# A change to a kernel

A Trainium2 kernel in raw Bass. Each change is traced through the code before it is run; then its result is given, and at the end why.

## The inputs

The reference program's inputs, by name, type and shape:

~~~text
x: float32 [2, 1024, 256]
ctx_1024: float32 [2, 154, 256]
mask_BxS2_bf1: bool [2, 154]
mask_Bx1xSxS2_if1: int32 [2, 1, 1024, 154]
L0_attn_W_DKV: float32 [256, 64]
L0_attn_W_UK: float32 [64, 256]
L0_attn_W_UV: float32 [64, 256]
L0_attn_W_UQ: float32 [256, 256]
L0_attn_W_O: float32 [256, 256]
L0_xattn_gm: float32 [256]
L0_xattn_bm: float32 [256]
L0_xattn_gl: float32 [256]
L0_xattn_bl: float32 [256]
L0_xattn_Wq: float32 [256, 1024]
L0_xattn_Wk: float32 [256, 1024]
L0_xattn_Wv: float32 [256, 1024]
L0_xattn_Wo: float32 [1024, 256]
L0_ffn_router_w: float32 [256, 8]
L0_ffn_router_b: float32 [8]
L0_ffn_expert_w: float32 [8, 256, 256]
L0_ffn_expert_b: float32 [8, 256]
L1_attn_Wqkv: float32 [768, 256]
L1_attn_bqkv: float32 [768]
L1_attn_Wproj: float32 [256, 256]
L1_attn_bproj: float32 [256]
L1_xattn_Wq: float32 [256, 256]
L1_xattn_bq: float32 [256]
L1_xattn_Wk: float32 [256, 256]
L1_xattn_bk: float32 [256]
L1_xattn_Wv: float32 [256, 256]
L1_xattn_bv: float32 [256]
L1_xattn_Wo: float32 [256, 256]
L1_xattn_bo: float32 [256]
L1_ffn_w_gate: int32 [768, 256]
L1_ffn_w_up: int32 [768, 256]
L1_ffn_w_down: int32 [256, 768]
L2_attn_in_proj_w: float32 [256, 1024]
L2_attn_conv_w: float32 [512, 4]
L2_attn_conv_b: float32 [512]
L2_attn_x_proj_w: float32 [512, 48]
L2_attn_dt_proj_w: float32 [16, 512]
L2_attn_dt_proj_b: float32 [512]
L2_attn_A_log: float32 [512, 16]
L2_attn_D: float32 [512]
L2_attn_out_proj_w: float32 [512, 256]
L2_attn_ln_g: float32 [256]
L2_attn_ln_b: float32 [256]
L2_attn_ff_w1: float32 [256, 1024]
L2_attn_ff_b1: float32 [1024]
L2_attn_ff_w2: float32 [1024, 256]
L2_attn_ff_b2: float32 [256]
L2_xattn_w_sim: float32 [768]
L2_xattn_b_sim: float32 [1]
L2_xattn_W_qv: float32 [1024, 256]
L2_xattn_b_qv: float32 [256]
L2_ffn_ln1_w: float32 [256]
L2_ffn_ln2_w: float32 [256]
L2_ffn_wq: float32 [256, 256]
L2_ffn_wk: float32 [256, 256]
L2_ffn_wv: float32 [256, 256]
L2_ffn_wo: float32 [256, 256]
L2_ffn_gate_w: float32 [8, 256]
L2_ffn_w1: float32 [8, 512, 256]
L2_ffn_w2: float32 [8, 256, 512]
L2_ffn_w3: float32 [8, 512, 256]
L3_attn_W_DQ: float32 [128, 16]
L3_attn_W_UQ: float32 [16, 128]
L3_attn_W_DKV: float32 [256, 16]
L3_attn_W_UKV: float32 [32, 256]
L3_attn_W_QR: float32 [64, 16]
L3_attn_W_KR: float32 [64, 16]
L3_attn_W_O: float32 [16, 16]
L3_attn_q_norm_w: float32 [16]
L3_attn_k_norm_w: float32 [16]
L3_xattn_Wq: float32 [256, 256]
L3_xattn_Wk: float32 [256, 256]
L3_xattn_Wv: float32 [256, 256]
L3_xattn_Wo: float32 [256, 256]
L3_xattn_bo: float32 [256]
L3_ffn_wq: float32 [256, 256]
L3_ffn_bq: float32 [256]
L3_ffn_wk: float32 [256, 256]
L3_ffn_bk: float32 [256]
L3_ffn_wv: float32 [256, 256]
L3_ffn_bv: float32 [256]
L3_ffn_wo: float32 [256, 256]
L3_ffn_bo: float32 [256]
L3_ffn_ln1_g: float32 [256]
L3_ffn_ln1_b: float32 [256]
L3_ffn_ln2_g: float32 [256]
L3_ffn_ln2_b: float32 [256]
L3_ffn_wr: float32 [256, 8]
L3_ffn_w1: float32 [8, 256, 1024]
L3_ffn_b1: float32 [8, 1024]
L3_ffn_w2: float32 [8, 1024, 256]
L3_ffn_b2: float32 [8, 256]
~~~

## The kernel

This version passes the check below. Parts that the changes do not touch are left out, as marked.

~~~python
from contextlib import ExitStack
import numpy as np
import concourse.bass as bass
from concourse import mybir
F32 = mybir.dt.float32
# ... lines 6 to 11 stand in the diff
NEG = -1e30
BIG = 1e30
S = 1024
NT = 16
KC = 154
D = 256
QH = 96
QM = 98
class Lane:
    def __init__(self, sem):
        self.sem = sem
        self.items = []
        self.count = 0
        self.seen = {}
    def after(self, toks):
        for sem, value in toks:
            if self.seen.get(sem.name, 0) < value:
                self.seen[sem.name] = value
                self.items.append(waiter(sem, value))
    def put(self, fn, toks=(), inc=True):
        self.after(toks)
        if inc:
            self.count += 1
            self.items.append(counted(fn, self.sem))
        else:
            self.items.append(fn)
        return (self.sem, self.count)
# ... lines 39 to 41 left out
def waiter(sem, value):
    return lambda e: e.wait_ge(sem, value)
def counted(fn, sem):
    return lambda e: fn(e).then_inc(sem, 1)
def bc(ap, shape):
    return ap.broadcast_to(list(shape))
def build(nc, ins, out, phases):
    ctx = ExitStack()
    with ctx:
        def sem(name):
            return ctx.enter_context(nc.semaphore(name))
        pe = Lane(sem("s_pe"))
        ac = Lane(sem("s_act"))
        dv = Lane(sem("s_dve"))
        gp = Lane(sem("s_pool"))
# ... lines 57 to 68 stand in the diff
                return ap
            names = "abcd"[:len(dims)]
            return ap.rearrange(f"p ({' '.join(names)}) -> p {' '.join(names)}",
                                **{k: v for k, v in zip(names, dims)})
        class Heap:
            def __init__(self, lo, hi):
                self.lo, self.hi, self.at = lo, hi, lo
            def take(self, dims, dt=F32, p0=0, p1=128):
                n = int(np.prod(dims))
                words = n if dt in (F32, I32) else (n + 1) // 2
                off = self.at
                self.at += words
                assert self.at <= self.hi, (self.at, self.hi)
                return view(off, dims, dt, p0, p1)
            def clear(self):
                self.at = self.lo
# ... lines 85 to 91 stand in the diff
        ident = consts[:, 0:128]
        anti = consts[:, 128:256]
        rep16 = consts[0:16, 256:384]
        maskS_f = consts[:, 384:512]
        maskT_f = consts[:, 512:640]
# ... lines 97 to 103 left out
        ones = fixed.take([128])
        identb = fixed.take([128], BF16)
        maskS = fixed.take([128], BF16)
        maskT = fixed.take([128], BF16)
        def mm(o, l, r, start, stop, w=(), inc=False, tile=None):
            if tile is None:
                return pe.put(lambda e: e.matmul(o, l, r, start=start, stop=stop), w, inc)
            return pe.put(lambda e: e.matmul(o, l, r, start=start, stop=stop, tile_position=tile), w, inc)
        def tr(o, i, idn, w=(), inc=False):
            return pe.put(lambda e: e.transpose(o, i, idn), w, inc)
        def act(o, i, f, w=(), bias=None, scale=None, acc=None):
            kw = {}
            if bias is not None:
                kw["bias"] = bias
            if scale is not None:
                kw["scale"] = scale
            if acc is not None:
                kw["accum_out"] = acc
            return ac.put(lambda e: e.activation(o, i, f, **kw), w)
        def tt(q, o, a, b, op, w=()):
            return q.put(lambda e: e.tensor_tensor(o, a, b, op), w)
        def ts(q, o, a, s1, s2, op0, op1, w=()):
            if op1 is None:
                return q.put(lambda e: e.tensor_scalar(o, a, s1, None, op0), w)
            return q.put(lambda e: e.tensor_scalar(o, a, s1, s2, op0, op1), w)
        def stt(o, a, s, b, op0, op1, w=()):
            return dv.put(lambda e: e.scalar_tensor_tensor(out=o, in0=a, scalar=s, in1=b, op0=op0, op1=op1), w)
        def red(o, a, op, w=(), neg=False):
# ... lines 132 to 137 stand in the diff
            return q.put(lambda e: e.tensor_copy(o, i), w)
        def fill(q, o, v, w=()):
            return q.put(lambda e: e.memset(o, v), w)
        def recip(o, i, w=()):
            return dv.put(lambda e: e.reciprocal(o, i), w)
# ... lines 143 to 151 left out
        pf = {b: [] for b in range(8)}
        turn = [0]
        def evac_lane():
            turn[0] += 1
            return ac if turn[0] % 2 else dv
        class Load:
            def __init__(self, name):
                self.sem = sem(name)
                self.n = 0
# ... lines 161 to 194 left out
        def stats(src, n, heap, eps, rows=128, w=()):
            st = heap.take([n, 6])
# ... lines 197 to 211 left out
        def normalise(dst, src, mv, rs, i, rows=128, w=()):
            return ts(dv, dst, src, mv[0:rows, i, 0:1], rs[0:rows, i:i + 1], ALU.subtract, ALU.mult, w)
        def normalised(dst, src, heap, eps, w=()):
            st = heap.take([NT, 6])
# ... lines 216 to 220 left out
            def root(g):
# ... lines 222 to 225 left out
                s_ = slice(4 * g, 4 * g + 4)
                t = ts(dv, sd[:, s_], mv[:, s_, 1], eps, None, ALU.add, None, [t2])
                roots[g] = act(sd[:, s_], sd[:, s_], ACT.Sqrt, [t])
            def scale(g):
                s_ = slice(4 * g, 4 * g + 4)
# ... lines 231 to 276 left out
        def rms_T(src, wcol, eps, keep=None):
# ... lines 278 to 283 left out
            last = [(), ()]
# ... lines 285 to 297 left out
        def add_proj(dst, lhs, nchunks, rhs, bias=None, tiles=range(NT), w=(), banks=range(8)):
# ... lines 299 to 301 left out
            for g in range(0, len(tiles), 2):
                b = banks[n % len(banks)]
                n += 1
                for k in range(2):
                    i = tiles[g + k]
                    o = PS[:, b, 256 * k:256 * k + 256]
                    for c in range(nchunks):
                        last = (c == nchunks - 1) and bias is None
                        t = mm(o, lhs(c, i), rhs(c), c == 0, last, pf[b], inc=(last and k == 1))
                    if bias is not None:
                        t = mm(o, ones[0:1, 0:128], bias, False, True, (), inc=(k == 1))
                i = tiles[g]
                v = dst[:, i:i + 2, :]
                t = tt(dv, v, PS[:, b, :].rearrange("p (k c) -> p k c", k=2), v, ALU.add, [t])
                pf[b] = [t]
# ... lines 317 to 324 stand in the diff
                self.nk = (KV + 127) // 128
                self.vE = [scr.take([self.nk, 152]) for _ in range(2)]
                self.vh = [v[:, :, 0:136].rearrange("p t (h e) -> p t h e", e=17) for v in self.vE]
                self.P = [scr.take([2, 512]) for _ in range(2)]
                self.O = scr.take([NT, D])
                self.ST = [scr.take([2, 8, 112], BF16) for _ in range(3)]
                self.R = [scr.take([2, 8, 16]) for _ in range(3)]
                self.A = [scr.take([2, 8, 16]) for _ in range(3)]
                self.Oc = scr.take([512])
                self.Mst = scr.take([4, 4, 32], BF16)
                self.m2 = scr.take([4, 4, 2])
                self.nm = scr.take([4, 4])
                self.ri = scr.take([4, 4, 1])
                for v in self.vE:
                    fill(gp, v, 0.0)
                for v in self.ST:
                    fill(gp, v, 0.0)
                fill(gp, self.Mst, 0.0)
                g = gp.now
                full, part = KV // 128, KV % 128
                for v in self.vh:
                    fill(gp, v[:, 0:full, :, 16:17], 1.0, [g])
                    if part:
                        fill(gp, v[0:part, full, :, 16:17], 1.0, [g])
                for v in self.ST:
                    fill(gp, v[:, 1, :, QH:QM], 1.0, [g])
                self.ready0 = gp.now
                self.st_free = [[], [], []]
                self.r_free = [[], [], []]
                self.banks = [0, 1, 2, 3, 4, 5, 7]
                self.n_bank = 0
                self.seg_free = [[], []]
                self.seg_ready = [[], []]
                self.p_free = [[], []]
                self.n_prep = 0
            def prep(self, s):
                b, hh, par = s // 2, s % 2, s % 2
# ... lines 362 to 368 left out
                for t, rows, hq, hk in work:
                    st = {}
# ... lines 371 to 380 left out
            def split(self, b, hh, par, t, rows, hq, hk, st):
# ... lines 382 to 385 left out
                ps = PS[0:rows, bank, :]
                tok = self.qkv(b, hh, t, rows, hq, hk, ps, pf[bank])
                lo, hi = (0 if hq else 1), (2 if hk else 1)
# ... lines 389 to 391 left out
                if self.bias is not None:
                    bs = self.bias[0:rows, hh]
                    if hk:
                        rd.append(tt(dv, self.vh[par][0:rows, t, :, 0:16], ps[:, 256:384].rearrange("p (h d) -> p h d", h=8),
                                     bs[:, 256:384].rearrange("p (h d) -> p h d", h=8), ALU.add, [tok] + self.seg_free[par]))
                        self.seg_ready[par].append(rd[-1])
                    ta = tt(dv, a[0:rows, lo:hi], ps[:, 128 * lo:128 * hi].rearrange("p (z h d) -> p z h d", h=8, d=16),
                            bs[:, 128 * lo:128 * hi].rearrange("p (z h d) -> p z h d", h=8, d=16), ALU.add, w)
                    rd.append(ta)
                elif hk:
                    rd.append(act(self.vh[par][0:rows, t, :, 0:16], ps[:, 256:384].rearrange("p (h d) -> p h d", h=8),
                                  ACT.Copy, [tok] + self.seg_free[par]))
                    self.seg_ready[par].append(rd[-1])
                if self.post is not None:
                    dv.after(rd)
# ... lines 407 to 413 stand in the diff
                    v = ST[0:rows, z, :, 0:96].rearrange("p h (j d) -> p h j d", d=16)
                    if len(js) == 1:
                        return v[:, :, js[0], :]
                    step = js[1] - js[0]
                    return v[:, :, js[0]:js[-1] + 1:step, :]
                def dup(v, n):
                    return bc(v[0:rows].unsqueeze(2), [rows, 8, n, 16])
                done = []
                w = [ta] + self.st_free[x]
                if hq:
                    done.append(act(slots(0, [0, 1, 2]), dup(a[:, 0], 3), ACT.Copy, w))
                if hk:
                    done.append(act(slots(1, [0, 3]), dup(a[:, 1], 2), ACT.Copy, w))
                    done.append(act(slots(1, [5]), a[0:rows, 1], ACT.Copy, w))
                first = ST[0:rows, lo:hi, :, 0:16]
                t1 = tt(dv, R[0:rows, lo:hi], a[0:rows, lo:hi], first, ALU.subtract, done + self.r_free[x])
                if hq:
                    t2 = cp(dv, slots(0, [3, 4]), dup(R[:, 0], 2), [t1])
# ... lines 432 to 441 left out
            def turn(self, par, t, rows, z, st):
                bank = self.bank()
                x = st["x"]
                pb = PS[:, bank, :].bitcast(BF16).rearrange("p (h n) -> p h n", h=8)
# ... lines 446 to 454 left out
            def max_pieces(self, s, g, qb, u):
                par = s % 2
                qS, kS = self.qS[par], self.kS[par]
                b = s // 2
                pieces = []
                KV = self.KV
                st = {}
                if KV == S:
                    nh = (qb + 1) if self.causal else 2
                    for qt in range(4):
                        for j in range(4):
                            def piece(qt=qt, j=j):
                                h = 4 * g + j
                                q0 = 512 * qb + 128 * qt
                                for half in range(nh):
                                    bank = self.bank()
                                    n = 512
                                    diag = False
                                    if self.causal and half == nh - 1:
                                        n = 128 * (qt + 1)
                                        diag = True
                                    o = PS[:, bank, 0:n]
                                    tok = mm(o, qS[0:QH, h, q0:q0 + 128], kS[0:QH, h, 512 * half:512 * half + n],
                                             True, not diag, pf[bank] + self.seg_ready[par], inc=not diag)
                                    if diag:
                                        tok = mm(PS[:, bank, n - 128:n], identb, maskS, False, True, (), inc=True)
                                    e = red(self.m2[:, qt, j, half:half + 1], o, ALU.max, [tok] + st.get("w", []))
                                    pf[bank] = [e]
                            pieces.append(piece)
                else:
                    nh = 1
                    for qt in range(4):
                        for jj in range(2):
                            def piece(qt=qt, jj=jj):
                                bank = self.bank()
# ... lines 490 to 501 stand in the diff
                def fin1():
                    t = dv.now
                    if nh == 2:
                        t = red(self.nm, self.m2, ALU.max, [t], neg=True)
                    else:
                        t = ts(dv, self.nm, self.m2[:, :, :, 0], -1.0, None, ALU.mult, None, [t])
                    t = cp(dv, self.Mst[:, :, :, 0], self.nm, [t] + st_m["free"])
                    t = tt(dv, self.Mst[:, :, :, 1], self.nm, self.Mst[:, :, :, 0], ALU.subtract, [t])
                    st["m"] = t
                def fin2():
                    bank = self.bank()
                    pb = PS[:, bank, :].bitcast(BF16)
                    for qt in range(4):
                        tok = tr(pb[:, 128 * qt:128 * qt + 128], self.Mst[:, qt].rearrange("p j r -> p (j r)"), identb,
                                 [st["m"]] + pf[bank], inc=(qt == 3))
                    st_m["free"] = [tok]
                    es = []
                    for j in range(4):
                        es.append(cp(dv, qS[QH:QM, 4 * g + j, 512 * qb:512 * qb + 512], pb[32 * j:32 * j + 2, 0:512],
# ... lines 521 to 527 left out
            def exp_unit(self, s, g, qb, u, side):
                par, b, hh = s % 2, s // 2, s % 2
                qS, kS, vE = self.qS[par], self.kS[par], self.vE[par]
                nk = 4 * (qb + 1) if self.causal else self.nk
                q0 = 512 * qb
                steps = [(t, jj) for t in range(nk) for jj in range(2)]
                pend = None
                mw = self.m_ready[u]
                def pv(item):
                    t, jj, rows, lo, par2, tok = item
                    for k in range(2):
                        j = 2 * jj + k
                        x = mm(PS[32 * j:32 * j + 32, 6, lo:512], vE[:, t, 17 * (4 * g + j):17 * (4 * g + j) + 32],
                               self.P[par2][:, k, lo:512], t == 0, t == nk - 1, [tok] + (pf[6] if t == 0 else []),
# ... lines 542 to 544 left out
                last = None
                for n, (t, jj) in enumerate(steps):
                    rows = min(128, self.KV - 128 * t)
                    lo = 0
                    diag = self.causal and t >= 4 * qb
                    if diag:
                        lo = 128 * (t - 4 * qb)
                    pr = n % 2
                    for k in range(2):
# ... lines 554 to 566 stand in the diff
                    side()
                    if pend is not None:
                        pv(pend)
                    pend = (t, jj, rows, lo, pr, e)
                    side()
                last = pv(pend)
                w = cp(ac, self.Oc, PS[:, 6, :], [last] + self.oc_free)
                pf[6] = [w]
                def finish():
                    bank = self.bank()
                    for qt in range(4):
                        tok = tr(PS[:, bank, 128 * qt:128 * qt + 128], self.Oc[:, 128 * qt:128 * qt + 128], ident,
                                 [w] + pf[bank], inc=(qt == 3))
# ... lines 580 to 582 left out
                    i0 = 8 * b + 4 * qb
# ... lines 584 to 588 left out
            def run(self):
# ... lines 590 to 601 left out
                for u, (s, g, qb) in enumerate(units):
# ... lines 603 to 627 left out
                    at = [0, 0]
# ... lines 629 to 662 left out
        def plain_qkv(wq, wtok):
            def f(b, hh, t, rows, hq, hk, ps, w):
                pe.after([wtok])
                r0 = b * S + 128 * t
                tok = None
                if hq and hk:
                    src, lo, hi = (lambda c: XNT[:, c, r0:r0 + 128]), 0, 384
                elif hq:
                    src, lo, hi = (lambda c: XNT[:, c, r0:r0 + 128]), 0, 128
                else:
                    k0 = KC * b + 128 * t
                    src, lo, hi = (lambda c: ctxT[:, c, k0:k0 + rows]), 128, 384
                for c in range(2):
                    tok = mm(ps[:, lo:hi], src(c), wq(c, hh, lo, hi), c == 0, c == 1, w, inc=(c == 1))
                return tok
            return f
        def w_seg(wap):
            v = wap.rearrange("p (c s n) -> p c s n", c=2, s=2)
            return lambda c, hh, lo, hi: v[:, c, hh, lo:hi]
# ... lines 682 to 684 left out
        W = {}
# ... lines 686 to 688 left out
        def phase_0():
            w, wt = W[0]
# ... lines 691 to 696 left out
            def qkv(b, hh, t, rows, hq, hk, ps, w):
# ... lines 698 to 701 left out
            att = Attention(S, True, qkv)
            layer_norm_T(keep=att.O)
            pe.after([wt])
            for k in range(4):
                for c in range(2):
                    t = mm(PS[0:64, k, :], dkv[:, c, :], XNT[:, c, 512 * k:512 * k + 512], c == 0, c == 1, pf[k], inc=(c == 1))
                t = cp(evac_lane(), ckv[0:64, 512 * k:512 * k + 512], PS[0:64, k, :], [t])
                pf[k] = [t]
            barrier()
            att.run()
            out_proj(att, wo, None, X, wt)
        def load_1():
            WA.clear()
            WB[1].clear()
            W[1] = [load_w(WA, "pk1"), load_w(WB[1], "pk1o"), (scr_mask(), None)]
        def scr_mask():
            return None
        def phase_1():
            (wa, ta), (wb, tb), _ = W[1]
            wq = wa[:, 0:2048].rearrange("p (c n) -> p c n", c=2)
            wk = wa[:, 2048:4096].rearrange("p (c n) -> p c n", c=2)
            wv = wa[:, 4096:6144].rearrange("p (c n) -> p c n", c=2)
            g = wa[:, 6144:6152].rearrange("p (z c) -> p z c", z=4)
            wo = wb[:, 0:2048].rearrange("p (k n) -> p k n", k=8)
            for q in lanes:
# ... lines 727 to 748 stand in the diff
                lm.add(ct[:, 2 * b, :], ins["ctx"][b, 0:128, :])
                lm.add(ct[0:26, 2 * b + 1, :], ins["ctx"][b, 128:154, :])
            dv.after([lm.ready])
            ts(dv, mk[0:1, 0:308], m8, -1.0, -NEG, ALU.add, ALU.mult)
            for b in range(2):
                for z in range(2):
                    rows = 128 if z == 0 else 26
                    i = 2 * b + z
                    mv, rs = stats(lambda _, i=i, rows=rows: ct[0:rows, i, :], 1, scr, 1e-5, rows=rows)
                    t = normalise(ct[0:rows, i, :], ct[0:rows, i, :], mv, rs, 0, rows)
                    for c in range(2):
                        p = tr(PS[:, i, 128 * c:128 * c + rows], ct[0:rows, i, 128 * c:128 * c + 128], ident[0:rows, 0:rows],
                               [t] + pf[i], inc=(c == 1))
                    for c in range(2):
                        t = ts(dv, fT[:, c, KC * b + 128 * z:KC * b + 128 * z + rows], PS[:, i, 128 * c:128 * c + rows],
                               g[:, 2, c:c + 1], g[:, 3, c:c + 1], ALU.mult, ALU.add, [p])
                    pf[i] = [t]
# ... lines 766 to 776 stand in the diff
            fill(gp, vE[0:26, 9, :, 64:65], 1.0, [gp.now])
            fill(gp, Mst, 0.0, [gp.now])
            barrier()
            def kvsrc(b, t, c):
                if t < 8:
                    return XNT[:, c, b * S + 128 * t:b * S + 128 * t + 128]
# ... lines 783 to 789 stand in the diff
                for hd in hds:
                    hd["q"] = [[], []]
                    hd["k"] = [[], [], []]
                for z, k in ((0, 0), (1, 0), (1, 1), (1, 2), (0, 1)):
                    def piece(z=z, k=k):
                        n = 512 if k < 2 else KC
# ... lines 796 to 826 stand in the diff
                def fin1():
                    t = red(nm, m2, ALU.max, [dv.now], neg=True)
                    hd["m"] = cp(dv, Mst[:, :, 64], nm, [t] + st["mst"])
                pcs.append(fin1)
                es = []
                for k in range(2):
# ... lines 833 to 839 stand in the diff
                        hd["rdy"] = es + [x for v in hd["q"] + hd["k"] for x in v]
                    pcs.append(fin2)
                return pcs
            def v_half(b, hh, w):
                for t in range(10):
# ... lines 845 to 849 left out
                    e = cp(evac_lane(), vE[0:rows, t, :, 0:64], PS[0:rows, bank, :].rearrange("p (h d) -> p h d", h=8), [tok] + w)
# ... lines 851 to 853 left out
            def exp_head(h, y, hd, side):
                hl = h % 8
                steps = [(qb, pr) for qb in range(2) for pr in range(5)]
                pend = []
                late = []
                def pv():
                    qb, pr, px, toks = pend.pop(0)
                    for k in range(2):
                        t = 2 * pr + k
                        tok = mm(PS[0:65, 6, :], vE[:, t, hl, :], P[px][:, k, :], t == 0, t == 9,
                                 toks + v_rdy + (pf[6] if t == 0 else []), inc=(k == 1))
                    st["p"][px] = [tok]
                    if pr == 4:
                        w = cp(ac, Oc[0:65, :], PS[0:65, 6, :], [tok] + st["oc"])
                        pf[6] = [w]
                        def finish():
                            for j in range(4):
                                tok = tr(PS[:, 7, 128 * j:128 * j + 65], Oc[0:65, 128 * j:128 * j + 128], ident[0:65, 0:65],
                                         [w] + pf[7], inc=(j == 3))
                            st["oc"] = [tok]
                            v4 = PS[:, 7, :].rearrange("p (t d) -> p t d", t=4)
                            r = recip(ri, v4[:, :, 64:65], [tok, dv.now])
                            e = tt(dv, O[:, 4 * qb:4 * qb + 4, 64 * hl:64 * hl + 64], v4[:, :, 0:64], bc(ri, [128, 4, 64]),
                                   ALU.mult, [r] + st["o_free"])
                            pf[7] = [e]
                        late.append(finish)
                for n, (qb, pr) in enumerate(steps):
                    px = n % 2
# ... lines 882 to 889 stand in the diff
                        e = [act(P[px][:, 0, :], PS[:, 2 * px, :], ACT.Exp, [tok] + st["p"][px], scale=0.125),
                             act(P[px][0:26, 1, :], PS[0:26, 2 * px + 1, :], ACT.Exp, [], scale=0.125)]
                    pf[2 * px] = e
                    pf[2 * px + 1] = e
# ... lines 894 to 896 left out
                    pend.append((qb, pr, px, e))
# ... lines 898 to 900 left out
                st["free"][y] = [pe.now]
# ... lines 902 to 908 left out
            for n, (b, h) in enumerate(order):
# ... lines 910 to 924 left out
                if fin is not None:
                    nxt = nxt[:2] + [fin] + nxt[2:]
                at = [0]
                def side(i, of, nxt=nxt, at=at):
                    while at[0] < min(len(nxt), -(-(i + 1) * len(nxt) // (of - 1))):
                        nxt[at[0]]()
                        at[0] += 1
                fin = exp_head(h, n % 4, hds[n], side)
# ... lines 933 to 939 stand in the diff
                        if i < 8:
                            x = i % 2
                            for c in range(4):
                                tok = tr(PS[:, 4 + x, 128 * c:128 * c + 128], O[:, i, 128 * c:128 * c + 128], ident,
                                         pf[4 + x] + [odone], inc=(c == 3))
                            e = cp(ac, OT[:, x], PS[:, 4 + x, :].rearrange("p (c n) -> p c n", c=4), [tok] + ot_free[x])
                            pf[4 + x] = [e]
                            ev[i] = e
                        if i > 0:
                            k = i - 1
                            bk = 6 + k % 2
                            for c in range(4):
                                tok = mm(PS[:, bk, 0:256], OT[:, k % 2, c, :], wo[:, 4 * hh + c, :], c == 0, c == 3, pf[bk] + [ev[k]], inc=(c == 3))
                            ot_free[k % 2] = [tok]
                            xv = X[:, 8 * b + k, :]
# ... lines 955 to 960 stand in the diff
            s = heap.take([NT])
            r = heap.take([NT])
            t = red(mx, l, ALU.max, w)
            t = tt(dv, p, l, bc(mx.unsqueeze(2), [128, NT, 8]), ALU.subtract, [t])
# ... lines 965 to 968 left out
        def first_max(l, heap, w=()):
# ... lines 970 to 973 left out
            t = tt(dv, sc, l, bc(mx.unsqueeze(2), [128, NT, 8]), ALU.is_equal, [t])
            t = tt(dv, sc, sc, bc(rev.unsqueeze(1), [128, NT, 8]), ALU.mult, [t])
            t = red(mx, sc, ALU.max, [t])
            t = tt(dv, oh, sc, bc(mx.unsqueeze(2), [128, NT, 8]), ALU.is_equal, [t])
# ... lines 978 to 992 left out
        def phase_2():
            w, wt = W[2]
# ... lines 995 to 1023 left out
            last = dv.now
            n = 0
            for i in range(NT):
                for e2 in range(4):
# ... lines 1028 to 1032 left out
                    for k in range(2):
                        t2 = stt(X[:, i, :], PS[:, b, 256 * k:256 * k + 256], G[:, i, 2 * e2 + k:2 * e2 + k + 1], X[:, i, :],
                                 ALU.mult, ALU.add, [t, last])
                        last = t2
# ... lines 1037 to 1040 left out
        def phase_3():
            w, wt = W[3]
# ... lines 1043 to 1059 left out
            for i in range(8):
                x = i % 2
                ts_ = []
                for b in range(2):
                    for z in range(2):
                        bank = 4 * x + 2 * b + z
                        lo, hi = (0, 512) if z == 0 else (512, 768)
# ... lines 1067 to 1094 left out
        def phase_4():
            w, wt = W[4]
# ... lines 1097 to 1101 left out
            att = Attention(KC, False, plain_qkv(wq, wt), bias=rows[:, 0:768].rearrange("p (s n) -> p s n", s=2))
# ... lines 1103 to 1111 left out
        def phase_5():
            wi, wt = W[5]
# ... lines 1114 to 1177 left out
        def phase_6():
            WA.clear()
            wa, ta = load_w(WA, "pk6")
            wb, tb = W[6][0]
            at = [0]
# ... lines 1183 to 1220 left out
            hl = scr.take([16, 4])
# ... lines 1222 to 1266 left out
            def pre_b(sq, ready, free, between=None):
# ... lines 1268 to 1273 left out
                for half in range(2):
                    s_ = slice(512 * half, 512 * half + 512)
                    e = cp(ac, dbl[0:16, s_], PS[0:16, 4 + half, :], [p] + free)
                    ee.append(e)
                for half in range(2):
                    s_ = slice(512 * half, 512 * half + 512)
# ... lines 1280 to 1478 left out
        def phase_7():
# ... lines 1480 to 1496 left out
            rr = scr.take([308])
# ... lines 1498 to 1586 left out
        def phase_8():
            w, wt = W[8]
# ... lines 1589 to 1600 left out
            att = Attention(S, False, plain_qkv(w_seg(w[:, 0:1536]), wt))
# ... lines 1602 to 1644 left out
            ta = red(m1, l, ALU.max, [t])
            tb = red(m2, lm, ALU.max, [t])
# ... lines 1647 to 1738 left out
        def phase_9():
            w, wt = W[9]
# ... lines 1741 to 1752 left out
            def qkv(b, hh, t, rows, hq, hk, ps, w):
                r0 = b * S + 128 * t
                return mm(ps[:, 0:512], XNT[:, hh, r0:r0 + 128], flat[:, 0:512], True, True, w, inc=True)
            def post(b, hh, t, ps, w, a):
                t1 = tt(dv, a.rearrange("p z h d -> p (z h) d"), ps[:, 0:256].rearrange("p (h d) -> p h d", d=16),
# ... lines 1758 to 1761 left out
            att = Attention(S, True, qkv, post=post)
# ... lines 1763 to 1769 left out
            t1 = cp(dv, sm[0:16, 0:64], PS[0:16, 0, 0:64], [p])
# ... lines 1771 to 1792 left out
            att.run()
            barrier()
            to_T(lambda i, c: att.O[:, i, 128 * c:128 * c + 128], lambda c, k: XNT[:, c, 512 * k:512 * k + 512], 2, lambda i: [])
# ... lines 1796 to 1804 left out
                pf[bk] = [t]
        def load_10():
            WB[0].clear()
            W[10] = load_w(WB[0], "pk10")
# ... lines 1809 to 1840 stand in the diff
            att.run()
            out_proj(att, w_rows(w[:, 1536:2048]), None, X, wt)
        def load_11():
            WB[1].clear()
            W[11] = load_w(WB[1], "pk11")
        def phase_11():
            w, wt = W[11]
            WA.clear()
            H = WA.take([NT, D])
# ... lines 1850 to 1855 left out
            att = Attention(S, False, plain_qkv(w_seg(w[:, 0:1536]), wt), bias=row[:, 0:768].rearrange("p (s n) -> p s n", s=2))
            for q in lanes:
                q.after([wt, ld.ready])
# ... lines 1859 to 1946 left out
            def down(item):
                e, w2, b2, hr = item
# ... lines 1949 to 1969 left out
            for e in range(8):
# ... lines 1971 to 1974 left out
                b2 = ring[y][:, 4104:4360]
# ... lines 1976 to 2004 left out
        def places(ohs, heap, t):
# ... lines 2006 to 2012 left out
            for z, oh in enumerate(ohs):
                f = oh.rearrange("p i e -> p (i e)")
                p1 = mm(PS[:, 2 * z + 1, 0:128], upper, f, True, True, [t] + pf[2 * z + 1], inc=True)
                p2 = mm(PS[:, 2 * z + 2, 0:128], ones, f, True, True, pf[2 * z + 2], inc=True)
                t1 = cp(dv, tot[z][:, :, 1:NT + 1], PS[:, 2 * z + 2, 0:128].rearrange("p (i e) -> p e i", e=8), [p2, zz])
                pf[2 * z + 2] = [t1]
                if z == 1:
                    t1 = cp(dv, tot[1][:, :, 0], of[0][:, :, NT], [t1, dv.now])
# ... lines 2021 to 2027 left out
        def move_rows(o, oo, i, io, bound, s):
            return lambda e: e.indirect_dma_start(o, oo, i, io, bounds_check=bound, oob_is_err=False).then_inc(s, 16)
# ... lines 2030 to 2034 left out
        def scatter_rows(dst, bound, src, idx, w):
            l = rows_load("d_scatter")
            gp.after(w)
            for i in range(NT):
                gp.items.append(move_rows(dst, bass.IndirectOffsetOnAxis(idx[:, i:i + 1], 0), src[:, i, :], None, bound, l.sem))
                l.n += 16
            return l
        def combine(src, bound, yz, idx, g2, w, H):
            gp.after(w)
            for z in range(2):
                for k in range(4):
                    l = Load(f"d_gather{bound}_{z}_{k}")
                    for i in range(4 * k, 4 * k + 4):
                        gp.items.append(move_rows(yz[z][:, i, :], None, src, bass.IndirectOffsetOnAxis(idx[:, z, i:i + 1], 0), bound, l.sem))
# ... lines 2049 to 2079 left out
        lo = Load("d_out")
# ... lines 2081 to 2140 left out
def layout(I):
# ... lines 2142 to 2144 left out
    ctx = np.asarray(I["ctx_1024"])
# ... lines 2146 to 2202 left out
~~~

## The check

Each version is built for the chip and then run in the instruction-level simulator with its race detector on. The run must end, and the outputs must be finite and agree with the reference within bounds. A version can fail by a data race, a semaphore race, a deadlock, NaN or inf, wrong values, a read of memory that it has not written, or a refusal by the build. The simulator fills memory that was never written with NaN and refuses most reads of bytes that still belong to an earlier tile.

## Change 1, to the kernel above

~~~diff
--- before.py
+++ after.py
@@ -6,6 +6,7 @@
 BF16 = mybir.dt.bfloat16
 I32 = mybir.dt.int32
 U8 = mybir.dt.uint8
+F32R = mybir.dt.float32r
 ALU = mybir.AluOpType
 ACT = mybir.ActivationFunctionType
 AX = mybir.AxisListType
@@ -57,12 +58,24 @@
         sp = Lane(sem("s_sp"))
         lanes = [pe, ac, dv, gp]
         TOT = 53200
-        AR = ctx.enter_context(nc.sbuf_tensor("AR", [128, TOT], F32))
+        LOW = 20500
+        RRW = 17616
+        AR = ctx.enter_context(nc.sbuf_tensor("AR", [128, LOW], F32))
+        with nc.sbuf_tensor("SC", [128, TOT - LOW], F32) as SC:
+            pass
+        RR = ctx.enter_context(nc.sbuf_tensor("RR", [128, RRW], F32R))
+        SC1 = ctx.enter_context(nc.sbuf_tensor("SC1", [128, TOT - LOW - RRW], F32))
+        upper_part = {"now": SC}
         PS = ctx.enter_context(nc.psum_tensor("PS", [128, 8, 512], F32))
         def view(off, dims, dt=F32, p0=0, p1=128):
             n = int(np.prod(dims))
             words = n if dt in (F32, I32) else n // 2
-            ap = AR[p0:p1, off:off + words]
+            if off < LOW:
+                ap = AR[p0:p1, off:off + words]
+            elif upper_part["now"] is SC:
+                ap = SC[p0:p1, off - LOW:off - LOW + words]
+            else:
+                ap = SC1[p0:p1, off - LOW - RRW:off - LOW - RRW + words]
             if dt != F32:
                 ap = ap.bitcast(dt)
             if len(dims) == 1:
@@ -85,7 +98,7 @@
         fixed = Heap(0, 10000)
         WA = Heap(10000, 16300)
         WB = [Heap(16300, 18400), Heap(18400, 20500)]
-        scr = Heap(20500, TOT)
+        scr = Heap(LOW, TOT)
         X = fixed.take([NT, D])
         XNT = fixed.take([2, 2048])
         consts = fixed.take([840])
@@ -132,6 +145,8 @@
             if neg:
                 return dv.put(lambda e: e.tensor_reduce(o, a, AX.X, op, negate=True), w)
             return dv.put(lambda e: e.tensor_reduce(o, a, AX.X, op), w)
+        def high(o, i, w=()):
+            return ts(dv, o.bitcast(I32), i.bitcast(I32), -4096, None, ALU.bitwise_and, None, w)
         def cp(q, o, i, w=()):
             if q is ac:
                 return act(o, i, ACT.Copy, w)
@@ -317,8 +332,8 @@
                 toks.append(t)
             return toks
         class Attention:
-            def __init__(self, KV, causal, qkv, post=None, bound=None, bias=None):
-                self.KV, self.causal, self.qkv, self.post, self.bound, self.bias = KV, causal, qkv, post, bound, bias
+            def __init__(self, KV, causal, qkv, post=None, mask=None, bias=None):
+                self.KV, self.causal, self.qkv, self.post, self.mask, self.bias = KV, causal, qkv, post, mask, bias
                 self.qS = [scr.take([8, S], BF16) for _ in range(2)]
                 kn = S if KV == S else 160
                 self.kS = [scr.take([8, kn], BF16) for _ in range(2)]
@@ -407,7 +422,8 @@
                     ta, more = self.post(b, hh, t, ps, w, a)
                     rd += more
                 elif self.bias is None:
-                    ta = act(a[0:rows, lo:hi], ps[:, 128 * lo:128 * hi].rearrange("p (z h d) -> p z h d", h=8, d=16), ACT.Copy, w)
+                    ta = act(a[0:rows, lo:hi], ps[:, 128 * lo:128 * hi].rearrange("p (z h d) -> p z h d", h=8, d=16), ACT.Copy, w,
+                             scale=self.mask[2][:, 8 * b + t:8 * b + t + 1] if self.mask is not None and hq else None)
                     rd.append(ta)
                 pf[bank] = rd
                 def slots(z, js):
@@ -490,12 +506,13 @@
                                 q0 = 512 * qb + 128 * qt
                                 for k in range(2):
                                     h = 4 * g + 2 * jj + k
-                                    tok = mm(PS[:, bank, KC * k:KC * k + KC], qS[0:QH, h, q0:q0 + 128], kS[0:QH, h, 0:KC],
-                                             True, True, pf[bank] + self.seg_ready[par], inc=(k == 1))
+                                    o = PS[:, bank, KC * k:KC * k + KC]
+                                    last = self.mask is None
+                                    tok = mm(o, qS[0:QH, h, q0:q0 + 128], kS[0:QH, h, 0:KC],
+                                             True, last, pf[bank] + self.seg_ready[par], inc=(last and k == 1))
+                                    if not last:
+                                        tok = mm(o, identb, self.mask[0][:, 8 * b + 4 * qb + qt, :], False, True, inc=(k == 1))
                                 v = PS[:, bank, 0:2 * KC].rearrange("p (k n) -> p k n", k=2)
-                                if self.bound is not None:
-                                    bd = self.bound[0][:, 8 * b + 4 * qb + qt, :]
-                                    tok = tt(dv, v, v, bc(bd.unsqueeze(1), [128, 2, KC]), ALU.min, [tok])
                                 e = red(self.m2[:, qt, 2 * jj:2 * jj + 2, 0], v, ALU.max, [tok])
                                 pf[bank] = [e]
                             pieces.append(piece)
@@ -554,13 +571,13 @@
                         h = 4 * g + 2 * jj + k
                         bank = 2 * pr + k
                         tok = mm(PS[0:rows, bank, lo:512], kS[0:QM, h, 128 * t:128 * t + rows], qS[0:QM, h, q0 + lo:q0 + 512],
-                                 True, not diag, pf[bank] + mw, inc=(k == 1 and not diag))
+                                 True, not diag and self.mask is None, pf[bank] + mw, inc=(k == 1 and not diag and self.mask is None))
+                        if self.mask is not None:
+                            tok = mm(PS[0:rows, bank, :], identb[0:rows, 0:rows], self.mask[1][0:rows, t, b * S + q0:b * S + q0 + 512],
+                                     False, True, inc=(k == 1))
                         if diag:
                             tok = mm(PS[0:rows, bank, lo:lo + 128], identb, maskT, False, True, (), inc=(k == 1))
                     v = PS[0:rows, 2 * pr:2 * pr + 2, lo:512]
-                    if self.bound is not None:
-                        bt = self.bound[1][0:rows, t, b * S + q0:b * S + q0 + 512]
-                        tok = tt(dv, v, v, bc(bt.unsqueeze(1), [rows, 2, 512]), ALU.min, [tok])
                     e = act(self.P[pr][0:rows, :, lo:512], v, ACT.Exp, [tok] + self.p_free[pr], scale=0.25)
                     pf[2 * pr] = [e]
                     pf[2 * pr + 1] = [e]
@@ -727,22 +744,30 @@
                 q.after([ta, tb])
             KV = S + KC
             KR = 97
-            qT = [scr.take([S]) for _ in range(4)]
-            kT = [scr.take([KV]) for _ in range(4)]
-            qB = [scr.take([S], BF16) for _ in range(4)]
-            kB = [scr.take([KV], BF16) for _ in range(4)]
+            upper_part["now"] = SC1
+            scr.at = LOW + RRW
+            at = [0]
+            def rr(n):
+                at[0] += n
+                return RR[:, at[0] - n:at[0]]
+            qB = [rr(S) for _ in range(4)]
+            kB = [rr(KV) for _ in range(4)]
+            qL = [rr(S) for _ in range(4)]
+            kL = [rr(KV) for _ in range(4)]
+            hl_at = scr.at
+            hl = [scr.take([2, 512]) for _ in range(2)]
+            ct = view(hl_at, [4, D])
             for y in range(4):
-                for v, w_ in ((qT, 0.0), (qB, 0.0), (kT, 1.0), (kB, 1.0)):
+                for v, w_ in ((qB, 0.0), (kB, 1.0)):
                     fill(gp, v[y][64:128], w_, [gp.now])
             for y in range(4):
-                for v, w_ in ((qT, 1.0), (qB, 1.0), (kT, 0.0), (kB, 0.0)):
+                for v, w_ in ((qB, 1.0), (kB, 0.0)):
                     fill(gp, v[y][96:97], w_, [gp.now])
             layer_norm_T(mul=lambda c: g[:, 0, c:c + 1], add=lambda c: g[:, 1, c:c + 1], twice=True)
             fT = scr.take([2, 308])
             mk = scr.take([308])
             lm = Load("d_mask")
             mk8 = scr.take([308 // 4 + 1])
-            ct = scr.take([4, D])
             m8 = mk8.bitcast(U8)[0:1, 0:308]
             lm.add(m8, ins["mask8"])
             for b in range(2):
@@ -766,11 +791,12 @@
             vE = scr.take([10, 8, 65])
             P = [scr.take([2, 512]) for _ in range(2)]
             O = scr.take([8, 512])
-            OT = scr.take([2, 4, 128])
+            OT = P[0].rearrange("p a (b n) -> p a b n", b=4)
             Mst = scr.take([8, 65])
             m2 = scr.take([8, 3])
             nm = scr.take([8])
-            Oc = scr.take([512])
+            WB[0].clear()
+            Oc = WB[0].take([512])
             ri = scr.take([4, 1])
             fill(gp, vE[:, 9], 0.0, [gp.now])
             fill(gp, vE[:, 0:9, :, 64:65], 1.0, [gp.now])
@@ -783,7 +809,7 @@
                 lo = KC * b + 128 * (t - 8)
                 return fT[:, c, lo:lo + (128 if t == 8 else 26)]
             kvrows = [128] * 9 + [26]
-            st = {"p": [[], []], "oc": [], "free": [[], [], [], []], "mst": [], "o_free": [], "slot": 0}
+            st = {"p": [[], []], "oc": [], "free": [[], [], [], []], "mst": [], "o_free": [], "slot": 0, "hl": [[], []], "n": 0}
             def proj(b, j, hds):
                 pcs = []
                 ys = [2 * (j % 2), 2 * (j % 2) + 1]
@@ -796,31 +822,43 @@
                         for c in range(2):
                             src = XNT[:, c, b * S + 512 * k:b * S + 512 * k + 512] if k < 2 else fT[:, c, KC * b:KC * b + KC]
                             tok = mm(PS[:, 7, 0:n], (wk if z else wq)[:, c, 128 * j:128 * j + 128], src, c == 0, c == 1, pf[7], inc=(c == 1))
-                        F, H_ = (kT, kB) if z else (qT, qB)
+                        x = st["n"] % 2
+                        st["n"] += 1
+                        s_ = slice(512 * k, 512 * k + n)
+                        ps = PS[:, 7, 0:n]
+                        ta = high(hl[x][:, 0, 0:n], ps, [tok] + st["hl"][x])
+                        tb = tt(dv, hl[x][:, 1, 0:n], ps, hl[x][:, 0, 0:n], ALU.subtract, [ta])
+                        pf[7] = [tb]
+                        used = []
                         for i in range(2):
                             y = ys[i]
-                            s_ = slice(512 * k, 512 * k + n)
-                            v = PS[64 * i:64 * i + 64, 7, 0:n]
-                            ta = cp(dv, F[y][0:64, s_], v, [tok] + st["free"][y])
-                            tb = cp(ac, H_[y][0:64, s_], F[y][0:64, s_], [ta] + st["free"][y])
-                            w_ = [ta, tb]
+                            h_, l_ = [hl[x][64 * i:64 * i + 64, e, 0:n] for e in range(2)]
+                            up, lo = (l_, h_) if z else (h_, l_)
+                            L = (kL if z else qL)[y]
+                            w_ = [cp(ac, (kB if z else qB)[y][0:64, s_], h_, [ta] + st["free"][y])]
+                            if not z:
+                                w_.append(fill(gp, qB[y][64:65, s_], 0.0, st["free"][y] + [gp.now]))
+                            w_.append(cp(gp, L[0:64, s_], up, [tb, gp.now] + st["free"][y]))
+                            w_.append(cp(gp, L[64:128, s_], lo, [tb, gp.now] + st["free"][y]))
+                            used += w_
                             if z == 1 and k == 2 and j < 2:
-                                w_.append(cp(dv, F[y][96:97, s_], mk[0:1, KC * b:KC * b + KC], st["free"][y]))
-                                w_.append(cp(dv, H_[y][96:97, s_], mk[0:1, KC * b:KC * b + KC], st["free"][y]))
+                                w_.append(cp(dv, kB[y][96:97, s_], mk[0:1, KC * b:KC * b + KC], st["free"][y]))
                             hds[i]["k" if z else "q"][k] = w_
-                        pf[7] = [ta]
+                        st["hl"][x] = used
                     pcs.append(piece)
                 return pcs
             def maxes(y, hd):
                 pcs = []
+                last_mx = [None]
                 for qt in range(8):
                     for k in range(3):
                         def mx(qt=qt, k=k):
                             n = 512 if k < 2 else KC
                             bank = 4 + st["slot"] % 2
                             st["slot"] += 1
-                            tok = mm(PS[:, bank, 0:n], qB[y][0:KR, 128 * qt:128 * qt + 128], kB[y][0:KR, 512 * k:512 * k + n],
+                            tok = mm(PS[:, bank, 0:n], (qB[y][0:KR, 128 * qt:128 * qt + 128]), (kB[y][0:KR, 512 * k:512 * k + n]),
                                      True, True, pf[bank] + hd["q"][qt // 4] + hd["k"][k], inc=True)
+                            last_mx[0] = tok
                             e = red(m2[:, qt, k:k + 1], PS[:, bank, 0:n], ALU.max, [tok] + st["mst"])
                             pf[bank] = [e]
                         pcs.append(mx)
@@ -833,7 +871,7 @@
                     def fin2(k=k):
                         for j in range(4):
                             tok = tr(PS[0:65, 7, 128 * j:128 * j + 128], Mst[:, 4 * k + j, :], ident, [hd["m"]] + pf[7], inc=(j == 3))
-                        e = cp(dv, qT[y][64:65, 512 * k:512 * k + 512], PS[64:65, 7, :], [tok] + st["free"][y])
+                        e = cp(dv, qB[y][64:65, 512 * k:512 * k + 512], PS[64:65, 7, :], [tok, last_mx[0]])
                         pf[7] = [e]
                         st["mst"] = [tok]
                         es.append(e)
@@ -882,8 +920,10 @@
                     for k in range(2):
                         t = 2 * pr + k
                         rows = kvrows[t]
-                        tok = mm(PS[0:rows, 2 * px + k, :], kT[y][0:KR, 128 * t:128 * t + rows],
-                                 qT[y][0:KR, 512 * qb:512 * qb + 512], True, True, pf[2 * px + k] + hd["rdy"], inc=True)
+                        mm(PS[0:rows, 2 * px + k, :], (kB[y][0:KR, 128 * t:128 * t + rows]),
+                           (qB[y][0:KR, 512 * qb:512 * qb + 512]), True, False, pf[2 * px + k] + hd["rdy"])
+                        tok = mm(PS[0:rows, 2 * px + k, :], (kL[y][:, 128 * t:128 * t + rows]),
+                                 (qL[y][:, 512 * qb:512 * qb + 512]), False, True, inc=True)
                     if pr < 4:
                         e = [act(P[px], PS[:, 2 * px:2 * px + 2, :], ACT.Exp, [tok] + st["p"][px], scale=0.125)]
                     else:
@@ -933,7 +973,7 @@
                 if h % 8 == 7:
                     fin()
                     fin = None
-                    ot_free = [[], []]
+                    ot_free = [[pe.now], [pe.now]]
                     odone = dv.now
                     ev = {}
                     for i in range(9):
@@ -955,6 +995,8 @@
                             e = tt(dv, xv, PS[:, bk, 0:256], xv, ALU.add, [tok, dv.now])
                             pf[bk] = [e]
                     st["o_free"] = [pe.now]
+                    st["p"][0] = [pe.now]
+            upper_part["now"] = SC
         def softmax8(l, heap, w=()):
             mx = heap.take([NT])
             p = heap.take([NT, 8])
@@ -1809,32 +1851,31 @@
         def phase_10():
             w, wt = W[10]
             b1 = scr.take([NT, KC])
-            bT = scr.take([2, 2048])
+            an = scr.take([NT])
+            mq = scr.take([NT, KC], BF16)
+            mT = scr.take([2, 2048], BF16)
             row = scr.take([256])
             ld = Load("d_p10")
             ld.add(row, ins["pk10r"])
             mi = b1.bitcast(I32)
             for b in range(2):
                 ld.add(mi[:, 8 * b:8 * b + 8, :], ins["mask32"][b, 0].rearrange("(t p) k -> p t k", p=128))
-            att = Attention(KC, False, plain_qkv(w_seg(w[:, 0:1536]), wt), bound=(b1, bT))
+            att = Attention(KC, False, plain_qkv(w_seg(w[:, 0:1536]), wt), mask=(mq, mT, an))
             layer_norm_T(keep=att.O)
-            b2 = scr.take([NT, KC])
-            an = scr.take([NT])
             for q in lanes:
                 q.after([wt, ld.ready])
             t = ts(dv, b1, mi, 0.0, None, ALU.not_equal, None)
             t = red(an, b1, ALU.max, [t])
-            t1 = ts(dv, an, an, BIG, None, ALU.mult, None, [t])
-            t2 = ts(dv, b2, b1, 2 * BIG, None, ALU.mult, None, [t])
-            t2 = tt(dv, b2, b2, bc(an.unsqueeze(2), [128, NT, KC]), ALU.subtract, [t1, t2])
-            ts(dv, b1, b1, BIG, -1e9, ALU.mult, ALU.add, [t2])
+            t = ts(dv, b1, b1, 1.0, -NEG, ALU.subtract, ALU.mult, [t])
+            t2 = tt(dv, mq, b1, bc(an.unsqueeze(2), [128, NT, KC]), ALU.mult, [t])
             for k in range(4):
                 for z in range(2):
                     rows = 128 if z == 0 else 26
-                    bk = 2 * (k % 4) + z
+                    bk = 2 * k + z
+                    pb = PS[:, bk, 0:256].bitcast(BF16)
                     for j in range(4):
-                        p = tr(PS[0:rows, bk, 128 * j:128 * j + 128], b2[:, 4 * k + j, 128 * z:128 * z + rows], ident, [t2] + pf[bk], inc=(j == 3))
-                    t = cp(evac_lane(), bT[0:rows, z, 512 * k:512 * k + 512], PS[0:rows, bk, :], [p])
+                        p = tr(pb[0:rows, 128 * j:128 * j + 128], mq[:, 4 * k + j, 128 * z:128 * z + rows], identb, [t2] + pf[bk], inc=(j == 3))
+                    t = cp(evac_lane(), mT[0:rows, z, 512 * k:512 * k + 512], pb[0:rows, :], [p])
                     pf[bk] = [t]
             barrier()
             add_bias(X, row)
~~~

### Trace

**Step 1. Hunks in order.**
- `F32R` is added.
- `AR` shrinks to `LOW`. `SC` is allocated and released, then `RR` (float32r) and `SC1` take the upper words. `view` selects a handle.
- `scr` starts at `LOW`, and `high` masks with -4096.
- `Attention`: `bound` becomes `mask`. The q copy gains a `scale`. The two `min` operations become identity matmuls adding a mask.
- Phase 1: `qT/kT` go. `qB/kB/qL/kL` sit in `RR`, `hl` is staging, `ct` aliases `hl`, `OT` aliases `P[0]`, and `Oc` moves to `WB[0]`.
- `proj`, `maxes`, `fin2` and the score matmuls are rewritten on bank 7, banks 4 and 5, and banks 0 to 3. `ot_free` and `st["p"][0]` are extended.
- Phase 10: `bT`, `b2` become bf16 `mq`, `mT`, with `an` as scale.

**Step 2. Address map.** `SC` holds 53200 - 20500 = 32700 words. `RR` plus `SC1` is 17616 + 15084 = 32700, so total SBUF is unchanged at 212800 bytes. With stack allocation both pairs cover the same bytes. `view` subtracts `LOW + RRW` for `SC1`, and `scr.at = LOW + RRW` makes the first offset 0. `RR` needs 4*1024 + 4*1178 = 8808, doubled to 17616, which equals `RRW`. `rr` closes over `at`, rebound later by the head loop, but all `rr` calls precede that.

**Step 3. Does phase 1 fit in `SC1`?** `hl` 2048, `fT` 616, `mk` 308, `mk8` 78, `vE` 5200, `P` 2048, `O` 4096, `Mst` 520, `m2` 24, `nm` 8, `ri` 4: total 14950 words, or 59800 bytes of 60336. That leaves 536 bytes, 134 words. Four `stats` calls take at least 6 words each. `layer_norm_T` may take statistics too: `normalised` takes 96 words for `st` alone, and whether `layer_norm_T` calls it on `scr`, or restores `scr.at`, is in left-out lines. The printed takes fit; a real risk remains open here.

**Step 4. `ct` over `hl`.** `ct` is 1024 words on `hl[0]`. Its last readers are the transposes before `barrier()`. The first `high` write comes in a `proj` piece after that barrier.

**Step 5. The split, first trip.** `tok` ends the bank 7 projection. `high(hl[0][:,0])` waits `tok`. `tb` subtracts, waiting `ta`, and `pf[7] = [tb]` covers both reads because `tb` waits on `ta`. The mask 0xFFFFF000 leaves 11 stored mantissa bits. The Trainium skill ("DVE: scalar operands, raw-bit mode") says bit-vector immediates are raw 32-bit patterns and the AND is exact; both views are int32. How the builder encodes -4096 is unseen. PSUM is only read, on VectorE, at 4 bytes.
Copies: `qB[0:64]` waits `ta`. The GpSimd copies to `L[0:64]` and `L[64:128]` wait `tb`, `gp.now` and `free[y]`, and read only SBUF. On trip 3, x is 0 again and `st["hl"][0]` holds trip 1's copies on ACT and GpSimd, the latter behind `tb`, so the overwrite is ordered; the last trip alternates the same way.

**Step 6. Algebra.** For q, `L` is [h; l]; for k it is [l; h]. The second matmul gives qh·kl + ql·kh, and the first gives qh·kh plus the extra rows. Only ql·kl is dropped. Rows 65..95 of `qB` are 0 against ones. Row 96 is 1 in q and the mask in `kB`. Both operands of each matmul are float32r, and every writer of `RR` outputs under that dtype.

**Step 7. Row 64 now serves two uses.** The maxima read `qB[0:97]`, so row 64 must be 0. Does the previous head's negative maximum survive? `fill(gp, qB[y][64:65, s_], 0.0, ...)` waits `free[y]`, taken after the old head's reads, and its token is in `hd["q"]`, awaited by `mx`. `fin2` then writes row 64 after `last_mx[0]`. Both q halves were awaited by earlier `mx` trips (qt 0..3 and 4..7), so the zero fill is ordered before it. `last_mx` lies later on PE than `free[y]`, replacing the removed wait. Rounding that maximum shifts numerator and denominator together.

**Step 8. Score accumulation.** For `2*px + k`, a `start` matmul without increment is followed by one with `start=False, inc=True` on the same columns. Nothing opens another group in that bank between them. The Trainium skill's PSUM page says a matmul without `first_mm` adds where the bit is set, which the first has just done, also for rows 0..25. The ACT waits on the last k=1 token; MATMULs complete in program order.

**Step 9. `OT` over `P[0]`.** 2*512 words match [2,4,128]. `ot_free = [[pe.now],[pe.now]]` follows `fin()`, so every PV read of `P[0]` is done. Afterwards `st["p"][0] = [pe.now]` holds the next ACT write until output matmul reads end. The later slot reuse awaits `ot_free[k % 2]`.

**Step 10. `Oc` in `WB[0]`.** `W[1]` occupies `WA` and `WB[1]`, so the current weights do not overlap. Whether `load_2` fills `WB[0]` while phase 1 runs is left out; nothing printed shows it.

**Step 11. Masked attention maxima.** Each k half does `start` then identity times `mq` on 154 columns. k=1's `start` clears bank bits after k=0's group is complete; its data stays. The removed DVE `min` waited `tok`; `red` now waits the final mask matmul.

**Step 12. Masked exp.** nk is 2 with rows 128 and 26. The stationary operand is `identb[0:26,0:26]` and the moving one `mT[0:26,1,...]`, written for exactly 26 rows. The increment moved onto the k=1 mask matmul. For a null mask the old flags return.

**Step 13. Phase 10 values.** `b1` becomes 0 or -1e30, and times `an` gives the mask. A wholly masked row has `an` = 0: q is 0 and the mask 0, hence uniform weights, as the old clamp gave. `red(an)` precedes the rewrite of `b1` by token, and the last multiply follows both. `an` has columns 8b+t over 128 rows, legal as a per-partition scale. Context-only items take `None`. bf16 transposes go to 512 aligned bf16 slots, adjacent and even; banks run 2k+z = 0..7. The barrier before `att.run()` publishes `an`, `mq` and `mT`.

**Step 14. Weighing.** No printed line gives an unordered access or wrong value. Open risks are the 134 spare words, `WB[0]` prefetch, and builder acceptance of float32r memsets and copies, on which the Trainium skill does not say. The riskiest new access is the row-64 overwrite, closed by `[tok, last_mx[0]]`. The forecast is a pass, with a build refusal as the main alternative.

Verdict before the run: it passes the check (chance of passing: 66 in 100).

### Result

The version was refused by the build.

~~~text
AssertionError: memset: ap has dtype dt.float32r, which MEMSET cannot write (the compiler back end fails NEFF generation with NCC_IXCG864, an ISA check); memset a float32 bitcast of the access pattern instead, ap.bitcast(dt.float32), which fills it with the constant's float32 bits (a float32r matmul truncates the low 12 mantissa bits of whatever the tile holds)
  line 2143, in build: @block.gpsimd
  line 2146, in _: f(e)
  line 46, in <lambda>: return lambda e: fn(e).then_inc(sem, 1)
  line 155, in <lambda>: return q.put(lambda e: e.memset(o, v), w)
~~~

## Trying a fix

Step 14 named float32r memsets as an open risk. The refused MEMSET comes from `fill` on `RR`, whose slices are `dt.float32r`: the phase 1 fills of `[64:128]` and `[96:97]`, and `qB[y][64:65, s_]` in `proj`. Each needs `.bitcast(F32)`; only these three fills target `RR`.

~~~diff
--- before.py
+++ after.py
@@ -760,8 +760,8 @@
             for y in range(4):
                 for v, w_ in ((qB, 0.0), (kB, 1.0)):
-                    fill(gp, v[y][64:128], w_, [gp.now])
+                    fill(gp, v[y][64:128].bitcast(F32), w_, [gp.now])
             for y in range(4):
                 for v, w_ in ((qB, 1.0), (kB, 0.0)):
-                    fill(gp, v[y][96:97], w_, [gp.now])
+                    fill(gp, v[y][96:97].bitcast(F32), w_, [gp.now])
             layer_norm_T(mul=lambda c: g[:, 0, c:c + 1], add=lambda c: g[:, 1, c:c + 1], twice=True)
             fT = scr.take([2, 308])
@@ -838,5 +838,5 @@
                             w_ = [cp(ac, (kB if z else qB)[y][0:64, s_], h_, [ta] + st["free"][y])]
                             if not z:
-                                w_.append(fill(gp, qB[y][64:65, s_], 0.0, st["free"][y] + [gp.now]))
+                                w_.append(fill(gp, qB[y][64:65, s_].bitcast(F32), 0.0, st["free"][y] + [gp.now]))
                             w_.append(cp(gp, L[0:64, s_], up, [tb, gp.now] + st["free"][y]))
                             w_.append(cp(gp, L[64:128, s_], lo, [tb, gp.now] + st["free"][y]))
~~~

All three fills now write float32 words to the same bytes with the same waits. The constants 0.0 and 1.0 have zero low mantissa bits, so truncation to float32r leaves them exact. No space or token changes. The refusal could have hidden another one, in the copies to float32r or the -4096 mask, and `WB[0]` remains unproved. A pass is more likely than not. Chance of passing: 77 in 100.

The patched version passed the check.

The pass confirms that the three `.bitcast(F32)` writes remove the refusal, and that the build and the check also accept the float32r copies and the -4096 mask. The patch cures the fault for the check, adds no wait and gives up no part of the change; it was not run on a chip. The three edits ran together, so no run shows that each was needed.

## Why change 1 failed

The case turns on one rule, which the build's message supplies: a `memset` may not write an operand whose dtype is float32r, whatever constant it carries. Before the change the phase 1 tiles were `F32` or `BF16` views, so the `fill` calls on `[64:128]` and `[96:97]` were legal; the `fill` of `qB[y][64:65, s_]` in `proj` is new. The new `rr(n)` returns slices of `RR` as declared, without the `bitcast` through which `view` gives other dtypes.

On a chip. The build refuses this version, so no program exists and nothing reaches a chip.

The trace in hindsight. Step 6 took "every writer of `RR` outputs under that dtype" as favourable, though for `memset` that is the fault. Step 14 listed the memsets as an open risk, but its forecast was still a pass. The printed lines gave the facts to set side by side: `RR` declared `F32R`, `rr` without a bitcast and `fill` as plain `memset`, while `high` bitcasts its operands. The rule itself came with the message.

Step 7 examined the call in `proj` for order only. Step 3's sum of the printed takes holds, 14950 of 15084 words, and the patched version keeps those takes. The 134 spare words and the use of `WB[0]` for `Oc`, left open there and in step 10, brought no failure in the run.

To carry over. When tiles move into a buffer declared float32r, list each instruction that writes them and check opcode against output dtype. The builder refuses `memset` there, and a float32 bitcast of the operand lets it write the constant's float32 bits. A float32r matmul truncates the low 12 mantissa bits, which are already zero in 0.0 and 1.0.
